# A change to a kernel

A Trainium2 kernel in raw Bass. Each change is traced through the code before it is run; then its result is given, and at the end why.

## The inputs

From the reference program:

~~~python
kernel_name = 'mk_hybrid_d1_jaxref_r8_fc5d6f'
~~~

The reference program's inputs, by name, type and shape:

~~~text
L0_attn_a_x: float32 [1, 2048, 128]
L0_attn_a_adaptive_scale: float32 [16]
L0_attn_a_Wq: float32 [1024, 128]
L0_attn_a_bq: float32 [1024]
L0_attn_a_Wk: float32 [1024, 128]
L0_attn_a_bk: float32 [1024]
L0_attn_a_Wv: float32 [1024, 128]
L0_attn_a_bv: float32 [1024]
L0_attn_a_Wo: float32 [128, 1024]
L0_attn_a_bo: float32 [128]
L0_attn_a_gamma: float32 [128]
L0_attn_a_beta: float32 [128]
L0_attn_b_w_aq: float32 [128, 8, 128]
L0_attn_b_w_ak: float32 [128, 8, 128]
L0_attn_b_w_av: float32 [128, 8, 128]
L0_attn_b_w_ao: float32 [8, 128, 128]
L0_ffn_W1: float32 [128, 512]
L0_ffn_b1: float32 [512]
L0_ffn_W2: float32 [512, 128]
L0_ffn_b2: float32 [128]
~~~

## The kernel

This version passes the check below. Parts that the changes do not touch are left out, as marked.

~~~python
from contextlib import ExitStack
import numpy as np
import concourse.bass as bass
from concourse import mybir
F32 = mybir.dt.float32
F32R = mybir.dt.float32r
F16 = mybir.dt.float16
I32 = mybir.dt.int32
ALU = mybir.AluOpType
ACT = mybir.ActivationFunctionType
X_AXIS = mybir.AxisListType.X
P = 128
T = 2048
D = 128
TILES = T // P
BLK = 512
BLOCKS = T // BLK
BT = BLK // P
EPS = 1e-5
HA, DA = 16, 64
SCALE_A = DA ** -0.5
ITER_A = HA // 2
# ... lines 23 to 25 left out
SLOTS_A = 4
LAG_A = 3
PR_SLOTS = 3
HEAD_STEPS = (0, 4)
MOVES = 6
RINGS_A = 3
WV_AT = 2 * DA
WCOL = WV_AT + DA
# ... lines 34 to 36 left out
HB, DB = 8, 128
# ... lines 38 to 45 left out
SLOTS_B = 4
PR_SLOTS_B = 3
INTER = 512
CH = INTER // P
SETTLE = [("y", 0), ("y", 1), ("y", 2), ("x", 0), ("x", 1), ("y", 3), ("x", 2), ("x", 3)]
SLOTS_LN = 8
# ... lines 52 to 57 stand in the diff
def ring_items_a(ul, step, first, last):
    hs, qb = divmod(ul, BLOCKS)
    ahead, at = (1, 2 * step + 4) if step < 6 else (2, 2 * step - 12)
# ... lines 61 to 69 left out
    if not (last and hs == 1) and qb < 3 and step in HEAD_STEPS:
        part = HEAD_STEPS.index(step)
# ... lines 72 to 84 left out
    for qb, steps in enumerate(PLAN_B):
        for step, words in enumerate(steps):
# ... lines 87 to 104 left out
    hs, qb = divmod(ul, BLOCKS)
    items = []
    for item in ITEMS_OF_PLAN_B[qb, step]:
# ... lines 108 to 110 left out
        if item[0] in ("turned", "output") and first and ul == 0:
# ... lines 112 to 117 left out
    hs, qb = divmod(ul, BLOCKS)
# ... lines 119 to 121 left out
RING_A = count_items(ring_items_a, UNITS_A, lambda ul: STEPS_A)
RING_A_LAST = count_items(ring_items_a, UNITS_A, lambda ul: STEPS_A, last=True)
LEAD_A = BLOCKS + 2 + 16 + 1 + 4
ROWS_LEAD = BLOCKS + 16
# ... lines 126 to 131 left out
SKIP = 2
END_A = LEAD_A - SKIP + 1 + (ITER_A - 1) * RING_A + RING_A_LAST + 2
# ... lines 134 to 152 left out
    for g, (it, ul, step) in enumerate(PLACES_B):
        items_at[g] = []
        for item in ring_items_b(ul, step, it == 0, it == ITER_B - 1):
# ... lines 156 to 172 left out
    it, ul, step = PLACES_B[g - delay]
    return [(it * 2 + ul // BLOCKS, n, item[1]) for n, item in ITEMS_B[g - delay] if item[0] == "project"]
def build(nc, x, adaptive_scale, Wq, bq, Wk, bk, Wv, bv, Wo, bo, gamma, beta,
          w_aq, w_ak, w_av, w_ao, W1, b1, W2, b2, rope_cos, rope_sin, out):
    ctx = ExitStack()
    with ctx:
        def sb(name, shape, dt=F32):
            return ctx.enter_context(nc.sbuf_tensor(name, shape, dt))
        def pb(name, shape):
            return ctx.enter_context(nc.psum_tensor(name, shape, F32))
        def sem(name):
            return ctx.enter_context(nc.semaphore(name))
        X = sb("X", [P, TILES, D])
        XN = sb("XN", [P, TILES, D])
        XNT = sb("XNT", [P, T])
# ... lines 188 to 204 stand in the diff
        F = sb("F", [P, 2, BLK])
        HS = sb("HS", [P, BLOCKS, BLK], F16)
        LS = sb("LS", [P, BLOCKS, BLK], F16)
        score0 = sb("score0", [P, HA])
        biases = sb("biases", [P, HA])
        bias_squares = sb("bias_squares", [P, HA])
        qk_sums = sb("qk_sums", [P, HA])
        qk_parts = sb("qk_parts", [P, 2, HA])
        qk_bound = sb("qk_bound", [P, 2, HA])
        qk_exp = sb("qk_exp", [P, 2, HA])
        qk_up = sb("qk_up", [P, 2, HA])
        qk_down = sb("qk_down", [P, 2, HA])
# ... lines 217 to 225 stand in the diff
        rowmask = sb("rowmask", [BT, BT, P])
        bo_b = sb("bo_b", [P, D])
        gamma_b = sb("gamma_b", [P, D])
        beta_b = sb("beta_b", [P, D])
        b2_b = sb("b2_b", [P, D])
# ... lines 231 to 240 left out
        ones_f = sb("ones_f", [P, P])
# ... lines 242 to 258 left out
        sraw = F[:, 1, P:P + HA]
        WH, WL = (SHARED[:, i * HA * WCOL // 2:(i + 1) * HA * WCOL // 2].bitcast(F16).rearrange(
            "p (h c) -> p h c", c=WCOL) for i in range(2))
        QKB = SHARED[:, HA * WCOL:HA * WCOL + HA]
        wo_at = HA * WCOL + HA
        WoT = SHARED[:, wo_at:wo_at + 8 * D].rearrange("p (j c) -> p j c", c=D)
        A2 = SHARED[:, wo_at + 8 * D:wo_at + 8 * D + T].rearrange("p (t c) -> p t c", c=D)
# ... lines 266 to 274 stand in the diff
        VBS = PAB[:, :].bitcast(F16).rearrange("p (a t c) -> p a t c", a=2, c=VB)
        w_scaled = PAB[:, half_ab:2 * half_ab].rearrange("p (h c) -> p h c", c=P)
        bv_wide = PAB[:, 0:8 * P].rearrange("p (j c) -> p j c", c=P)
        PRA = [PR[:, 0, :], PR[:, 1, :], VF[:, :, :].rearrange("p a q -> p (a q)")]
        PRB = [PR[:, 0, 0:BLK], PR[:, 0, BLK:2 * BLK], PBUF[:, 4 * BLK:5 * BLK]]
        PAH = PBUF[:, 0:2 * BLK].bitcast(F16).rearrange("p (s q) -> p s q", s=SLOTS_B)
        PAL = PBUF[:, 2 * BLK:4 * BLK].bitcast(F16).rearrange("p (s q) -> p s q", s=SLOTS_B)
# ... lines 282 to 290 left out
        RING = [pb(f"RING{i}", [P, BLK]) for i in range(2)]
        OO = pb("OO", [P, 2 * BLK])
        O = [OO[:, 0:BLK], OO[:, BLK:2 * BLK]]
        RING3 = [RING[0], RING[1], O[1]]
        QUARTER = [ST[i // 2][:, (i % 2) * BLK:(i % 2 + 1) * BLK] for i in range(4)]
        SB = [QUARTER[0], QUARTER[1]]
        OB = [(O[0], QUARTER[2]), (O[1], QUARTER[2])]
        TURN_B = [O[0], QUARTER[0], QUARTER[1], O[0]]
        RING3B = [RING[0], RING[1], QUARTER[3]]
# ... lines 300 to 303 left out
        fw_in = sem("fw_in")
        consts = sem("consts")
# ... lines 306 to 311 stand in the diff
        p_low_ready_b = sem("p_low_ready_b")
        vb_high = sem("vb_high")
# ... lines 314 to 327 left out
        wt_put = sem("wt_put")
# ... lines 329 to 335 left out
        wt_act = sem("wt_act")
# ... lines 337 to 352 left out
        bweights = sem("bweights")
# ... lines 354 to 360 left out
        def phase(n):
            s = Phase()
            s.ring_put = sem(f"ring_put_{n}")
            s.ring_taken = sem(f"ring_taken_{n}")
# ... lines 365 to 374 left out
        sa, sbb = phase("a"), phase("b")
# ... lines 376 to 378 left out
        def move_queries(eng, hs, blk):
            q = slice(blk * BLK, (blk + 1) * BLK)
            high, low = HS[:, blk, :], LS[:, blk, :]
            for dst, src in ((QL16[hs][0:DA, q], high[0:DA, :]), (QL16[hs][DA:P, q], low[0:DA, :]),
                             (QH16[hs][DA:P, q], high[0:DA, :])):
                eng.dma_start(dst, src).then_inc(parts_moved[blk], 16)
        def move_keys(eng, hs, blk, moved):
            q = slice(blk * BLK, (blk + 1) * BLK)
            high, low = HS[:, blk, :], LS[:, blk, :]
            for dst, src in ((KH16[hs][0:DA, q], high[DA:P, :]), (KH16[hs][DA:P, q], high[DA:P, :]),
                             (KL16[hs][DA:P, q], low[DA:P, :])):
                eng.dma_start(dst, src).then_inc(moved[blk], 16)
        block = ctx.enter_context(nc.Block())
        @block.sync
        def _(sp):
            xin = x[0].rearrange("(t p) c -> p t c", p=P)
            for b in range(BLOCKS):
                sp.dma_start(X[:, b * BT:(b + 1) * BT, :], xin[:, b * BT:(b + 1) * BT, :]).then_inc(x_in[b], 16)
            sp.dma_start(wqk_raw[0:DA, :, :], Wq.rearrange("(h d) c -> d h c", d=DA)).then_inc(w_in, 16)
            sp.dma_start(wqk_raw[DA:P, :, :], Wk.rearrange("(h d) c -> d h c", d=DA)).then_inc(w_in, 16)
            sp.dma_start(braw[:, 0:DA], bq.rearrange("(h d) -> h d", d=DA)).then_inc(w_in, 16)
            sp.dma_start(braw[:, DA:P], bk.rearrange("(h d) -> h d", d=DA)).then_inc(w_in, 16)
            sp.dma_start(sraw, adaptive_scale.partition_broadcast(P)).then_inc(w_in, 16)
            sp.dma_start(wv_raw, Wv.rearrange("(j p) c -> p j c", p=P)).then_inc(vw_in, 16)
            sp.dma_start(wo_raw, Wo.rearrange("p (j c) -> p j c", c=P)).then_inc(vw_in, 16)
            sp.dma_start(bv_col[:, :], bv.rearrange("(j p) -> p j", p=P), allow_slow_non_contiguous=True
                         ).then_inc(vw_in, 16)
            for dst, src in ((bo_b, bo), (gamma_b, gamma), (beta_b, beta), (b2_b, b2)):
                sp.dma_start(dst[:, :], src.partition_broadcast(P)).then_inc(c_in, 16)
            sp.dma_start(b1c[:, :], b1.rearrange("(j p) -> p j", p=P), allow_slow_non_contiguous=True
                         ).then_inc(fw_in, 16)
            sp.dma_start(W1s[:, :], W1).then_inc(fw_in, 16)
            sp.dma_start(W2s[:, :, :], W2.rearrange("(j p) n -> p j n", p=P)).then_inc(fw_in, 16)
            wait(sp, wt_put, 8)
# ... lines 413 to 418 stand in the diff
                sp.wait_ge(sa.ring_taken, blk + 1)
                move_keys(sp, 0, blk, keys_lead)
            for blk in range(1, BLOCKS):
                move_queries(sp, 0, blk)
            for g in range(ITER_A * G_A):
                head = g // STEPS_A // BLOCKS
                for n, item in ITEMS_A[g]:
                    if item[0] == "project":
                        sp.wait_ge(sa.ring_taken, n + 1)
                        wait(sp, sa.scores, head * BLOCKS * STEPS_A)
                        move_keys(sp, (head + 1) % 2, item[1], parts_moved)
                        move_queries(sp, (head + 1) % 2, item[1])
# ... lines 431 to 437 stand in the diff
                sp.dma_start(oout[:, b * BT:(b + 1) * BT, :], X[:, b * BT:(b + 1) * BT, :]).then_inc(out_done, 16)
            wait(sp, out_done, 16 * BLOCKS)
        @block.gpsimd
        def _(pool):
            tick = [0]
            def link(ins):
                tick[0] += 1
                ins.then_inc(pchain, 1)
                pool.wait_ge(pchain, tick[0])
# ... lines 447 to 465 left out
            for i in range(4):
                pool.wait_ge(wh_ready, i + 1)
                pool.tensor_tensor(WL[:, i * 4:i * 4 + 4, 0:P], w_scaled[:, i * 4:i * 4 + 4, :],
                                   WH[:, i * 4:i * 4 + 4, 0:P], ALU.subtract).then_inc(wl_ready, 1)
# ... lines 470 to 472 left out
            pool.tensor_tensor(bv_wide, bv_col[:, :].unsqueeze(2).broadcast_to((P, 8, P)),
                               vup[:, 0:1].unsqueeze(2).broadcast_to((P, 8, P)), ALU.mult).then_inc(bv_ready, 1)
# ... lines 475 to 482 left out
            pool.tensor_tensor(XN[:, :, :], XN[:, :, :], bo_b[:, :].unsqueeze(1).broadcast_to((P, TILES, D)),
                               ALU.add).then_inc(xbo, 1)
            pool.tensor_tensor(X[:, :, :], X[:, :, :], beta_b[:, :].unsqueeze(1).broadcast_to((P, TILES, D)),
                               ALU.add).then_inc(xbo, 1)
# ... lines 487 to 489 left out
            def scale_weights_b(head):
                pool.wait_ge(b_scaled, 1)
                pool.tensor_tensor(wb_tmp[:, head % 2, 0:2 * DB].rearrange("p (a c) -> p a c", c=DB),
                                   WQKB[:, head, :, :],
# ... lines 494 to 499 stand in the diff
                pool.tensor_tensor(WLB[:, head, :], wb_tmp[:, head % 2, :], WHB[:, head, :], ALU.subtract
                                   ).then_inc(wb_low, 1)
# ... lines 502 to 511 left out
            def add_b2(r, b):
                pool.wait_ge(xn_ready, (1 + 2 * r) * BLOCKS + b + 1)
                a = X[:, b * BT:(b + 1) * BT, :]
                pool.tensor_tensor(a, a, b2_b[:, :].unsqueeze(1).broadcast_to((P, BT, D)), ALU.add).then_inc(xb2, 1)
            half = DB // 2
            pool.wait_ge(wb_low, 1)
            for part, src in enumerate((WHB, WLB)):
                two = src[:, 0, 0:2 * DB].rearrange("p (a c) -> p a c", c=DB)
                pool.tensor_copy(swapped_b[:, part, :, 0:half], two[:, :, half:DB])
                pool.tensor_copy(swapped_b[:, part, :, half:DB], two[:, :, 0:half]).then_inc(swapped_ready, 1)
            for b in range(BLOCKS):
                add_b2(0, b)
            def rope_sum_b(j, item, f, swap):
                pool.wait_ge(sbb.ring_taken, item + 1)
                pool.tensor_tensor(f, f, swap, ALU.add).then_inc(sbb.rope_summed, 1)
            def low_b(hs, j, index, f):
                q = slice(j // 2 * BLK, (j // 2 + 1) * BLK)
                high, low = ((QH16, QL16), (KH16, KL16))[j % 2]
# ... lines 530 to 540 left out
            for g, (it, ul, step) in enumerate(PLACES_B):
# ... lines 542 to 544 left out
                pool.tensor_tensor(PAL[:, g % SLOTS_B, c0:BLK], PRB[g % PR_SLOTS_B][:, c0:BLK],
                                   PAH[:, g % SLOTS_B, c0:BLK], ALU.subtract).then_inc(p_low_ready_b, 1)
# ... lines 547 to 558 left out
        def _(act):
# ... lines 560 to 564 left out
            def transposed_block(n, bank):
                act.wait_ge(xnt_put, n + 1)
                b = n % BLOCKS
                act.activation(XNT[:, b * BLK:(b + 1) * BLK], bank, ACT.Copy).then_inc(xnt_ready, 1)
# ... lines 569 to 582 left out
            for half in range(2):
                act.activation(PAB[:, half * 8 * P:(half + 1) * 8 * P].rearrange("p (h c) -> p h c", c=P),
                               wqk_raw[:, half * 8:half * 8 + 8, :], ACT.Square, scale=16.0).then_inc(squared, 1)
# ... lines 586 to 588 left out
            def high_block(n, bank):
                act.wait_ge(xnt_put, n + 1)
                q = slice(n % BLOCKS * BLK, (n % BLOCKS + 1) * BLK)
                act.activation(XH[:, q], bank[:, :], ACT.Copy).then_inc(xh_ready, 1)
# ... lines 593 to 598 left out
            for b in range(2):
                high_block(2 + b, O[b])
                act.wait_ge(sa.ring_taken, b + 1)
                move_keys(act, 0, b, keys_lead)
            act.wait_ge(vscale_ready, 2)
            for i in range(2):
                act.wait_ge(wt_put, 4 + i + 1)
                act.activation(WH[:, i * 8:(i + 1) * 8, WV_AT:WCOL], QUARTER[i].rearrange("p (a c) -> p a c", c=DA),
                               ACT.Copy, scale=vup[:, 0:1]).then_inc(wv_high, 1)
            for i in range(2):
# ... lines 609 to 618 stand in the diff
                act.wait_ge(sa.scores, g + 1)
                head = u // BLOCKS
                scale = exp_scale[:, head:head + 1]
                act.activation(PRA[g % PR_SLOTS], ST[step % 2][:, :], ACT.Exp, scale=scale)
# ... lines 623 to 628 stand in the diff
                wait(act, ffn_put, r * BLOCKS + b - 1)
                act.activation(HID[b % 2][:, j, :], QUARTER[j], ACT.Relu, bias=b1c[:, j:j + 1]
                               ).then_inc(hid_ready, 1)
# ... lines 632 to 634 left out
            def high_weights_b(head):
                act.wait_ge(wb_put, head + 1)
                act.activation(WHB[:, head, :], wb_tmp[:, head % 2, :], ACT.Copy).then_inc(wb_high, 1)
# ... lines 638 to 672 left out
            def high_part_b(hs, j, index, scores_before, f):
# ... lines 674 to 676 left out
                high = (QH16, KH16)[j % 2]
                act.activation(high[hs][:, q], f, ACT.Copy).then_inc(sbb.high_ready, 1)
            def values_high_b(hs, part, bank, item):
                act.wait_ge(sbb.ring_put, item + 1)
                act.activation(VBS[:, hs, part * BT:(part + 1) * BT, V1B_AT:V2B_AT],
                               bank[:, :].rearrange("p (t c) -> p t c", c=DB), ACT.Copy).then_inc(vb_high, 1)
# ... lines 683 to 708 left out
            for g, (it, ul, step) in enumerate(PLACES_B):
# ... lines 710 to 712 left out
                scale = exp_scale_b[:, head:head + 1]
# ... lines 714 to 741 left out
        def _(dve):
            tick = [0]
            def link(ins):
                ins.then_inc(chain, 1)
                tick[0] += 1
                dve.wait_ge(chain, tick[0])
# ... lines 748 to 826 left out
            def power_of_two():
# ... lines 828 to 831 left out
                dve.tensor_scalar(vup[:, :].bitcast(I32), vexp[:, :].bitcast(I32), -1.0, float(204 << 23),
                                  ALU.mult, ALU.add).then_inc(vscale_ready, 1)
                dve.tensor_scalar(vdown[:, :].bitcast(I32), vexp[:, :].bitcast(I32), 1.0, float(50 << 23),
                                  ALU.mult, ALU.add).then_inc(vscale_ready, 1)
            def low_block(count, b, bank):
                dve.wait_ge(xh_ready, count)
                q = slice(b * BLK, (b + 1) * BLK)
                dve.tensor_tensor(XL[:, q], bank[:, :], XH[:, q], ALU.subtract).then_inc(xnt_ready, 1)
            scale_heads()
            for i in range(4):
                dve.wait_ge(wt_put, i + 1)
                dve.tensor_tensor(w_scaled[:, i * 4:i * 4 + 4, :].rearrange("p h (a c) -> p h a c", c=DA),
                                  QUARTER[i].rearrange("p (h a c) -> p h a c", a=2, c=DA),
                                  qk_table[:, i * 4:i * 4 + 4, :].unsqueeze(3).broadcast_to((P, 4, 2, DA)),
                                  ALU.mult).then_inc(wt_dve, 1)
            power_of_two()
            def take_projected_a(head, blk, bank, item):
                dve.wait_ge(sa.ring_put, item + 1)
# ... lines 850 to 854 left out
                dve.scalar_tensor_tensor(LS[:, blk, :], bank[:, :], bias, HS[:, blk, :],
                                         ALU.add, ALU.subtract).then_inc(sa.ring_taken, 1)
            def take_values_a(hs, half, bank, item):
                dve.wait_ge(sa.ring_put, item + 1)
# ... lines 859 to 861 left out
                dve.tensor_tensor(vp[:, :, V2_AT:VCOL], vf, vp[:, :, V1_AT:V2_AT], ALU.subtract
                                  ).then_inc(sa.ring_taken, 1)
            def take_max(s, bank, item, qt, c, width, chunks, last, unit):
                dve.wait_ge(s.ring_put, item + 1)
                dve.reduce_max(maxes[:, qt, c:c + 1], bank[:, 0:width], X_AXIS).then_inc(s.ring_taken, 1)
                if last:
                    dve.wait_ge(s.ring_taken, item + 1)
# ... lines 869 to 871 left out
            def take_max_a(bank, item, i, unit):
                dve.wait_ge(sa.ring_put, item + 1)
                dve.reduce_max(maxes[:, i // BLOCKS, i % BLOCKS:i % BLOCKS + 1], bank[:, :], X_AXIS
                               ).then_inc(sa.ring_taken, 1)
                if i == 15:
                    dve.wait_ge(sa.ring_taken, item + 1)
# ... lines 878 to 880 left out
            def take_rows(s, bank, item, dst, lift):
                dve.wait_ge(s.ring_put, item + 1)
                rows = bank[0:BT, 0:P].unsqueeze(1).broadcast_to((BT, BT, P))
                dve.scalar_tensor_tensor(dst.rearrange("p (a c) -> p a c", c=P), rows, lift, rowmask[:, :, :],
# ... lines 885 to 905 stand in the diff
                if part == 0:
                    link(dve.tensor_scalar(b_exp[:, :].bitcast(I32), b_bound[:, :].bitcast(I32), 1, 0x7F800000,
                                           ALU.arith_shift_right, ALU.bitwise_and))
                elif part == 1:
                    dve.tensor_scalar(b_up[:, :].bitcast(I32), b_exp[:, :].bitcast(I32), -1.0, float(199 << 23),
                                      ALU.mult, ALU.add)
                elif part == 2:
                    link(dve.tensor_scalar(b_down[:, :].bitcast(I32), b_exp[:, :].bitcast(I32), 1.0,
                                           float(55 << 23), ALU.mult, ALU.add))
# ... lines 915 to 929 stand in the diff
                o = O[0][:, 0:BT * V2_AT].rearrange("p (q c) -> p q c", c=V2_AT)
                link(dve.reciprocal(rden[:, :], o[:, :, 0]))
                dve.tensor_tensor(A2[:, qb * BT:(qb + 1) * BT, hs * DA:(hs + 1) * DA], o[:, :, V1_AT:V2_AT],
                                  rden[:, :].unsqueeze(2).broadcast_to((P, BT, DA)), ALU.mult
# ... lines 934 to 948 left out
            for c in range(BLOCKS):
# ... lines 950 to 952 left out
                if c == 1:
                    dve.wait_ge(c_in, 64)
                    dve.wait_ge(bo_put, 1)
                    dve.tensor_tensor(bo_b[:, :], bo_b[:, :], QUARTER[2][:, 0:D], ALU.add).then_inc(bo_ready, 1)
            take_rows(sa, RING3[ROWS_LEAD % 3], ROWS_LEAD, QH16[0][0:BT, 0:BLK], lifts[0:BT, 0:1])
            for half in range(2):
                n = VALUES_LEAD[half]
                take_values_a(0, half, RING3[n % 3], n)
# ... lines 961 to 976 stand in the diff
                        bound_heads_b(bank, n)
                    elif item[0] == "max":
# ... lines 979 to 985 left out
                    elif item[0] == "values":
                        take_values_a((head + 1) % 2, item[1], bank, n)
# ... lines 988 to 994 stand in the diff
                    if what == "x":
                        a = X[:, b * BT:(b + 1) * BT, :]
                        dve.wait_ge(y_ready, b + 1)
                        link(dve.tensor_tensor(a, a, XN[:, b * BT:(b + 1) * BT, :], ALU.add))
                    else:
                        dve.wait_ge(sa.ring_taken, END_A if b == 3 else END_A - 2)
# ... lines 1001 to 1007 left out
            normalise_a(UNITS_A - 1, ITER_A * UNITS_A)
            settle(3)
# ... lines 1010 to 1016 stand in the diff
            scale_and_shift(BLOCKS + 5)
            scale_and_shift(BLOCKS + 6)
# ... lines 1019 to 1026 left out
            def take_projected_b(j, bank, item, index):
                dve.wait_ge(sbb.ring_put, item + 1)
# ... lines 1029 to 1034 left out
                dve.tensor_tensor(SWAP[half:P, s, :], r[0:half, :], SIN[half:P, q], ALU.mult
                                  ).then_inc(sbb.ring_taken, 1)
# ... lines 1037 to 1047 left out
            def take_values_b(hs, part, bank, item, count):
                dve.wait_ge(vb_high, count)
                v = VBS[:, hs, part * BT:(part + 1) * BT, :]
                dve.tensor_tensor(v[:, :, V2B_AT:VB], bank[:, :].rearrange("p (t c) -> p t c", c=DB),
                                  v[:, :, V1B_AT:V2B_AT], ALU.subtract).then_inc(sbb.ring_taken, 1)
# ... lines 1053 to 1058 left out
            def take_block_b(b):
                for i in range(2):
                    j, item = 2 * b + i, PROJECT_AT[b] + 2 * i
                    q = slice(b * BLK, (b + 1) * BLK)
                    dve.wait_ge(sbb.ring_put, item + 1)
                    wait(dve, sbb.operands_ready, j - 3)
                    dve.tensor_tensor(F_LEAD[j % 4], RING3B[item % 3][:, :], COS[:, q], ALU.mult
                                      ).then_inc(sbb.ring_taken, 1)
                    dve.wait_ge(sbb.ring_put, item + 2)
                    dve.tensor_tensor(SWAP_LEAD[j % 4], RING3B[(item + 1) % 3][:, :], SIN[:, q], ALU.mult
                                      ).then_inc(sbb.ring_taken, 1)
# ... lines 1070 to 1076 left out
            dve.wait_ge(bweights, 16 * 6)
# ... lines 1078 to 1100 left out
            def take_settled(b, bank, item):
                dve.wait_ge(sbb.ring_put, item + 1)
                dve.tensor_copy(XNT[:, b * BLK:(b + 1) * BLK], bank[:, :]).then_inc(sbb.ring_taken, 1)
            for g, (it, ul, step) in enumerate(PLACES_B):
# ... lines 1105 to 1107 left out
                if place == 1:
                    dve.wait_ge(sbb.ring_taken, output_of_last_head_b(1) + 1)
# ... lines 1110 to 1115 left out
                for n, item in ITEMS_B[g]:
# ... lines 1117 to 1125 left out
                        take_rows(sbb, bank, n, MROW[0:BT, item[1] % 2, :], lifts_b[0:BT, h:h + 1])
                    elif item[0] == "project":
                        take_projected_b(item[1], bank, n, (head + 1) * 2 * BLOCKS + item[1])
# ... lines 1129 to 1146 stand in the diff
            for b in range(BLOCKS):
                take_ffn(1, b)
        @block.tensor
        def _(pe):
# ... lines 1151 to 1156 left out
            pe.transpose(RING[1][:, 0:HA], braw, ident[0:HA, 0:HA]).then_inc(bias_put, 1)
            for i in range(8):
# ... lines 1159 to 1174 left out
                src = (wqk_raw, wqk_raw, wqk_raw, wqk_raw, wv_raw, wv_raw, wo_raw, wo_raw)[i]
                at = (i if i < 4 else i % 2) * 4
# ... lines 1177 to 1179 left out
            def claim(s, item):
                wait(pe, s.ring_taken, item - 2)
            def claim_a(item):
                wait(pe, sa.ring_taken, item - RINGS_A + 1)
            def project_a(blk, item, head):
# ... lines 1185 to 1190 left out
                pe.matmul(bank[:, :], WH[:, head, 0:P], XL[:, q], start=False, stop=True).then_inc(sa.ring_put, 1)
            def values_a(half, item, head):
# ... lines 1193 to 1201 left out
                ins.then_inc(sa.ring_put, 1)
            def max_a(unit, i, item):
# ... lines 1204 to 1209 left out
                at = qb * BLK + qt * P
                pe.matmul(RING3[item % 3][:, :], QL16[head % 2][:, at:at + P], KH16[head % 2][:, c * BLK:(c + 1) * BLK],
                          start=True, stop=True).then_inc(sa.ring_put, 1)
            def rows_a(item, unit):
                claim_a(item)
                pe.wait_ge(sa.max_ready, unit + 1)
# ... lines 1216 to 1223 stand in the diff
                pe.wait_ge(s.max_ready, unit + 1)
                pe.transpose(bank[0:BT, 0:P], negmax[:, :], ident[:, :]).then_inc(s.ring_put, 1)
            def turned(s, bank, item, src, units_done):
                claim(s, item)
                pe.wait_ge(s.fourth_taken, units_done)
                pe.wait_ge(s.o_taken, units_done)
# ... lines 1230 to 1241 stand in the diff
                project_a(blk, blk, 0)
                pe.wait_ge(xn_ready, 2 + blk + 1)
                turn_block(2 + blk, 2 + blk, O[blk])
# ... lines 1245 to 1249 left out
            for c in range(BLOCKS):
# ... lines 1251 to 1255 left out
                if c == 1:
                    pe.wait_ge(wt_act, 2)
# ... lines 1258 to 1266 left out
            def pv_a(g, j):
# ... lines 1268 to 1274 left out
                for qt in range(BT):
                    at = j * BLK + qt * P
                    high, low = PA[:, step % SLOTS_A, at:at + P], PB[:, step % SLOTS_A, at:at + P]
                    o = O[0][:, qt * V2_AT:(qt + 1) * V2_AT]
                    pe.matmul(o, high, v[:, 0:V2_AT], start=(m == 0 and qt == 0), stop=False, skip_group_check=True)
                    pe.matmul(o[:, V1_AT:V2_AT], high, v[:, V2_AT:VCOL], start=False, stop=False,
                              skip_group_check=True)
                    ins = pe.matmul(o, low, v[:, 0:V2_AT], start=False, stop=(m == TILES - 1),
                                    skip_group_check=True)
                if j == 1:
# ... lines 1285 to 1295 stand in the diff
                for i in range(BT):
                    ins = pe.transpose(RING3[item % 3][:, i * P:(i + 1) * P], A2[:, qb * BT + i, :], ident[:, :])
                ins.then_inc(sa.ring_put, 1)
# ... lines 1299 to 1310 left out
            rows_item, turned_item = ROWS_LEAD, None
            def ring_item_a(n, item, u):
# ... lines 1313 to 1325 left out
                elif item[0] == "turned":
                    turned_a(n, (qb - 1) % BLOCKS, u)
                    turned_item = n
                else:
                    output_a(n, turned_item, (u - 1) // UNITS_A)
            for g in range(ITER_A * G_A):
                u, step = divmod(g, STEPS_A)
                head, qb = divmod(u, BLOCKS)
                if step == 0:
                    pe.wait_ge(sa.ring_taken, rows_item + 1)
# ... lines 1336 to 1413 left out
            def max_b(hs, qb, i, c, bank, item, head):
# ... lines 1415 to 1418 left out
                at = qb * BLK + i * P
# ... lines 1420 to 1426 left out
            def project_lead(b):
                pe.wait_ge(xnt_ready, 2 * BLOCKS + b + 1)
                q = slice(b * BLK, (b + 1) * BLK)
                for i in range(2):
# ... lines 1431 to 1434 left out
                    high, low = swapped_b[:, 0, i, :], swapped_b[:, 1, i, :]
# ... lines 1436 to 1481 left out
            def pv_b(g, half):
                it, ul, step = PLACES_B[g]
                hs, qb = divmod(ul, BLOCKS)
                if half == 0:
                    if step == 0:
                        pe.wait_ge(sbb.ring_taken, VALUES_OF_B[it * 2 + hs] + 1)
# ... lines 1488 to 1490 left out
                for qt in range(max(2 * half, step - BT * qb), 2 * half + 2):
                    if step == 0 and qt == 3:
                        wait(pe, sbb.fourth_taken, it * UNITS_B + ul)
                    bank, at = (OB[ul % 2][0], qt * V2B_AT) if qt < 3 else (OB[ul % 2][1], 0)
                    o = bank[:, at:at + V2B_AT]
                    tile = slice(qt * P, (qt + 1) * P)
                    high, low = PAH[:, g % SLOTS_B, tile], PAL[:, g % SLOTS_B, tile]
# ... lines 1498 to 1505 left out
            def settled_b(item, b):
# ... lines 1507 to 1510 left out
                ins.then_inc(sbb.ring_put, 1)
            turned_item_b = None
            def ring_item_b(n, item, it, ul):
# ... lines 1514 to 1527 left out
                elif item[0] == "turned":
                    turned(sbb, bank, n, AB, it * UNITS_B + ul)
                    turned_item_b = n
# ... lines 1531 to 1537 stand in the diff
                    scores_b(1)
                    for i, (qt, c) in enumerate(max_items_b(1)):
                        n = ROWS_LEAD_B + 1 + i
                        max_b(0, 1, qt, c, RING3B[n % 3], n, 0)
                    rows(sbb, RING3B[(LEAD_B - 1) % 3], LEAD_B - 1, 1)
# ... lines 1543 to 1559 left out
                    pv_b(g, half)
            n = END_B
            pe.wait_ge(sbb.ring_taken, settled_item_b(1) + 1)
# ... lines 1563 to 1569 stand in the diff
            for j in range(CH):
                hidden_part(1, 1, j)
            ffn_out(1, 0)
# ... lines 1573 to 1603 left out
~~~

## The check

Each version is built for the chip and then run in the instruction-level simulator with its race detector on. The run must end, and the outputs must be finite and agree with the reference within bounds. A version can fail by a data race, a semaphore race, a deadlock, NaN or inf, wrong values, a read of memory that it has not written, or a refusal by the build. The simulator fills memory that was never written with NaN and refuses most reads of bytes that still belong to an earlier tile. The race detector takes semaphore waits and drains, with what follows from them, as order. Queue order serves between TensorE's matmuls and transposes, except in the row-tile case below; on another engine it does not order a compute instruction's write after an earlier compute instruction's read, whatever the distance. It also counts as data races, when nothing orders them, two engines on one PSUM bank and 32-partition quadrant, reads included; two matmuls from different row tiles of one tiling mode into one bank and quadrant; and two Pool instructions in which different Q7 cores both read or both write the same 16 partitions, the cores being counted from each operand's start partition. A wait on an engine's compute instruction covers its earlier compute instructions. Most reads of SBUF or PSUM bytes last written under another tensor's name are refused, padding included.

## Change 1, to the kernel above

~~~diff
--- before.py
+++ after.py
@@ -52,6 +52,9 @@
 LIFT = float(np.log(2.0 ** 8))
 ROW_UNIT = 2.0 ** 15
 LIFT_B = float(np.log(2.0 ** 4))
+OUT_B = 3 * HB
+OUT_A = 4 * HB
+SCALES_B = 4 * HB + 1
 def steps_b(qb):
     return BT * (qb + 1)
 G_B = 2 * sum(steps_b(q) for q in range(BLOCKS))
@@ -188,17 +191,18 @@
         VP = sb("VP", [P, 2, TILES, VCOL], F16)
         PAB = sb("PAB", [P, TILES * VB])
         PBUF = sb("PBUF", [P, 3 * 2 * BLK])
-        WHB = sb("WHB", [P, HB, 3 * DB], F16)
-        WLB = sb("WLB", [P, HB, 3 * DB], F16)
-        wb_tmp = sb("wb_tmp", [P, 2, 3 * DB])
+        WHB = sb("WHB", [P, HB, 4 * DB], F16)
+        WLB = sb("WLB", [P, HB, 4 * DB], F16)
+        wb_tmp = sb("wb_tmp", [P, 2, 4 * DB])
         swapped_b = sb("swapped_b", [P, 2, 2, DB], F16)
-        b_sums = sb("b_sums", [P, 3 * HB])
-        b_bound = sb("b_bound", [P, 3 * HB])
-        b_exp = sb("b_exp", [P, 3 * HB])
-        b_up = sb("b_up", [P, 3 * HB])
-        b_down = sb("b_down", [P, 3 * HB])
+        b_sums = sb("b_sums", [P, SCALES_B])
+        b_bound = sb("b_bound", [P, SCALES_B])
+        b_exp = sb("b_exp", [P, SCALES_B])
+        b_up = sb("b_up", [P, SCALES_B])
+        b_down = sb("b_down", [P, SCALES_B])
         exp_scale_b = sb("exp_scale_b", [P, HB])
         lifts_b = sb("lifts_b", [P, HB])
+        back_b = sb("back_b", [P, HB])
         RAW = sb("RAW", [P, 4 * HA * DA])
         PR = sb("PR", [P, 2, 2 * BLK])
         VF = sb("VF", [P, 2, BLK])
@@ -217,9 +221,12 @@
         qk_table = sb("qk_table", [P, HA, 2])
         exp_scale = sb("exp_scale", [P, HA])
         lifts = sb("lifts", [P, HA])
-        AT = sb("AT", [P, BLK])
+        ATH = sb("ATH", [P, BLK], F16)
+        ATL = sb("ATL", [P, BLK], F16)
+        WOH = sb("WOH", [P, 8, D], F16)
+        WOL = sb("WOL", [P, 8, D], F16)
         AB = sb("AB", [P, BT, DB])
-        SHARED = sb("SHARED", [P, max(HA * WCOL + HA + 8 * D + T, 2 * T + HB * D)])
+        SHARED = sb("SHARED", [P, max(HA * WCOL + HA + 8 * D + T, 2 * T)])
         W1s = sb("W1s", [P, INTER])
         W2s = sb("W2s", [P, CH, D])
         ident = sb("ident", [P, P])
@@ -266,9 +273,9 @@
         XH, XL = XNT[:, 0:T // 2].bitcast(F16), XNT[:, T // 2:T].bitcast(F16)
         COS = SHARED[:, 0:T]
         SIN = SHARED[:, T:2 * T]
-        WAO = SHARED[:, 2 * T:2 * T + HB * D].rearrange("p (h c) -> p h c", c=D)
         WQKB = RAW[:, 0:HB * 2 * DB].rearrange("p (h a c) -> p h a c", a=2, c=DB)
         WVB = RAW[:, HB * 2 * DB:HB * 3 * DB].rearrange("p (h c) -> p h c", c=DB)
+        WAOB = RAW[:, HB * 3 * DB:HB * 4 * DB].rearrange("p (h c) -> p h c", c=DB)
         half_ab = SLOTS_A * BLK
         PA = PAB[:, 0:half_ab].bitcast(F16).rearrange("p (s q) -> p s q", s=SLOTS_A)
         PB = PAB[:, half_ab:2 * half_ab].bitcast(F16).rearrange("p (s q) -> p s q", s=SLOTS_A)
@@ -306,6 +313,8 @@
         b_squared = sem("b_squared")
         b_summed = sem("b_summed")
         b_scaled = sem("b_scaled")
+        wo_high = sem("wo_high")
+        wo_low = sem("wo_low")
         wb_put = sem("wb_put")
         wb_high = sem("wb_high")
         wb_low = sem("wb_low")
@@ -413,6 +422,7 @@
             sp.dma_start(WQKB[:, :, 0, :], w_aq).then_inc(bweights, 16)
             sp.dma_start(WQKB[:, :, 1, :], w_ak).then_inc(bweights, 16)
             sp.dma_start(WVB, w_av).then_inc(bweights, 16)
+            sp.dma_start(WAOB, w_ao.rearrange("h d m -> d h m")).then_inc(bweights, 16)
             sp.wait_ge(sa.ring_taken, 1)
             move_queries(sp, 0, 0)
             for blk in range(2, BLOCKS):
@@ -431,7 +441,6 @@
             wait(sp, sa.ring_taken, END_A)
             sp.dma_start(COS, rope_cos).then_inc(bweights, 16)
             sp.dma_start(SIN, rope_sin).then_inc(bweights, 16)
-            sp.dma_start(WAO, w_ao.rearrange("h d m -> d h m")).then_inc(bweights, 16)
             oout = out[0].rearrange("(t p) c -> p t c", p=P)
             for b in range(BLOCKS):
                 wait(sp, x_ready, BLOCKS + b + 1)
@@ -494,6 +503,9 @@
                                    b_up[:, 2 * head:2 * head + 2].unsqueeze(2).broadcast_to((P, 2, DB)), ALU.mult)
                 at = 2 * HB + head
                 pool.tensor_tensor(wb_tmp[:, head % 2, 2 * DB:3 * DB], WVB[:, head, :],
+                                   b_up[:, at:at + 1].broadcast_to((P, DB)), ALU.mult)
+                at = OUT_B + head
+                pool.tensor_tensor(wb_tmp[:, head % 2, 3 * DB:4 * DB], WAOB[:, head, :],
                                    b_up[:, at:at + 1].broadcast_to((P, DB)), ALU.mult).then_inc(wb_put, 1)
             def low_weights_b(head):
                 pool.wait_ge(wb_high, head + 1)
@@ -609,10 +621,14 @@
                 act.wait_ge(wt_put, 6 + i + 1)
                 act.activation(WoT[:, i * 4:i * 4 + 4, :], QUARTER[2 + i].rearrange("p (a c) -> p a c", c=P),
                                ACT.Copy, scale=vdown[:, 0:1]).then_inc(wt_act, 1)
-            act.wait_ge(bweights, 48)
-            for i in range(3):
+            act.wait_ge(wt_act, 2)
+            act.activation(VF[:, :, :].rearrange("p a q -> p (a q)"), WoT.rearrange("p j c -> p (j c)"), ACT.Square,
+                           scale=float(np.sqrt(D))).then_inc(b_squared, 1)
+            act.wait_ge(bweights, 64)
+            for i in range(4):
                 part = slice(i * 8 * DB, (i + 1) * 8 * DB)
-                act.activation(PBUF[:, part], RAW[:, part], ACT.Square, scale=float(np.sqrt(D))).then_inc(b_squared, 1)
+                dst = PBUF[:, part] if i < 3 else wb_tmp[:, :, :].rearrange("p a c -> p (a c)")
+                act.activation(dst, RAW[:, part], ACT.Square, scale=float(np.sqrt(D))).then_inc(b_squared, 1)
             for g in range(ITER_A * G_A):
                 u, step = divmod(g, STEPS_A)
                 wait(act, p_low_ready, g - PR_SLOTS + 1)
@@ -623,6 +639,9 @@
                 wait(act, sa.pv, g - SLOTS_A + 1)
                 act.activation(PA[:, step % SLOTS_A, :], ST[step % 2][:, :], ACT.Exp, scale=scale
                                ).then_inc(sa.exps, 1)
+                if (u, step) == (4, 0):
+                    act.wait_ge(b_scaled, 1)
+                    act.activation(WOH[:, :, :], WoT, ACT.Copy, scale=b_up[:, OUT_A:OUT_A + 1]).then_inc(wo_high, 1)
             def relu(r, b, j):
                 n = (r * BLOCKS + b) * CH + j
                 act.wait_ge(hid_put, n + 1)
@@ -885,21 +904,23 @@
                                          ALU.add, ALU.mult).then_inc(s.ring_taken, 1)
             def take_turned(s, bank, item):
                 dve.wait_ge(s.ring_put, item + 1)
-                dve.tensor_copy(AT[:, :], bank[:, :]).then_inc(s.ring_taken, 1)
-            def take_turned_b(bank, item, head):
-                dve.wait_ge(sbb.ring_put, item + 1)
-                at = 2 * HB + head
-                dve.tensor_scalar(AT[:, :], bank[:, :], b_down[:, at:at + 1], None, ALU.mult
-                                  ).then_inc(sbb.ring_taken, 1)
+                link(dve.tensor_copy(ATH[:, :], bank[:, :]))
+                dve.tensor_tensor(ATL[:, :], bank[:, :], ATH[:, :], ALU.subtract).then_inc(s.ring_taken, 1)
             def sum_squares_b(i):
                 dve.wait_ge(b_squared, i + 1)
-                src = PBUF[:, i * 8 * DB:(i + 1) * 8 * DB].rearrange("p (h c) -> p h c", c=DB)
-                dve.tensor_reduce(b_sums[:, i * 8:(i + 1) * 8], src, X_AXIS, ALU.add).then_inc(b_summed, 1)
+                if i == 0:
+                    dve.tensor_reduce(b_sums[:, OUT_A:OUT_A + 1], VF[:, :, :].rearrange("p a q -> p (a q)"), X_AXIS,
+                                      ALU.add).then_inc(b_summed, 1)
+                else:
+                    i -= 1
+                    src = PBUF[:, i * 8 * DB:(i + 1) * 8 * DB] if i < 3 else wb_tmp[:, :, :].rearrange("p a c -> p (a c)")
+                    dve.tensor_reduce(b_sums[:, i * 8:(i + 1) * 8], src.rearrange("p (h c) -> p h c", c=DB), X_AXIS,
+                                      ALU.add).then_inc(b_summed, 1)
             def bound_heads_b(bank, item):
                 dve.wait_ge(sa.ring_put, item + 1)
                 qk = 2 * HB
                 dve.tensor_scalar(b_bound[:, 0:qk], bank[:, 0:qk], 4.0, 1e35, ALU.max, ALU.min)
-                dve.tensor_scalar(b_bound[:, qk:3 * HB], bank[:, qk:3 * HB], 1e-30, 1e35, ALU.max, ALU.min
+                dve.tensor_scalar(b_bound[:, qk:SCALES_B], bank[:, qk:SCALES_B], 1e-30, 1e35, ALU.max, ALU.min
                                   ).then_inc(sa.ring_taken, 1)
                 dve.wait_ge(sa.ring_taken, item + 1)
             def scale_heads_b(part):
@@ -915,15 +936,19 @@
                 else:
                     down = b_down[:, 0:2 * HB].rearrange("p (h a) -> p h a", a=2)
                     up = b_up[:, 0:2 * HB].rearrange("p (h a) -> p h a", a=2)
+                    dve.tensor_tensor(back_b[:, :], b_down[:, 2 * HB:3 * HB], b_down[:, OUT_B:OUT_B + HB], ALU.mult)
                     dve.scalar_tensor_tensor(exp_scale_b[:, :], down[:, :, 0], 1.0 / DB, down[:, :, 1], ALU.mult,
                                              ALU.mult)
                     dve.scalar_tensor_tensor(lifts_b[:, :], up[:, :, 0], LIFT_B * DB, up[:, :, 1], ALU.mult,
                                              ALU.mult).then_inc(b_scaled, 1)
-            def take_output(s, bank, item, acc, qb):
+            def take_output(s, bank, item, acc, qb, back):
                 dve.wait_ge(s.ring_put, item + 1)
-                a = acc[:, qb * BT:(qb + 1) * BT, :]
-                dve.tensor_tensor(a, a, bank[:, :].rearrange("p (a c) -> p a c", c=D),
-                                  ALU.add).then_inc(s.ring_taken, 1)
+                a = acc[:, qb * BT:(qb + 1) * BT, :].rearrange("p a c -> p (a c)")
+                dve.scalar_tensor_tensor(a, bank[:, :], back, a, ALU.mult, ALU.add).then_inc(s.ring_taken, 1)
+            def split_wo():
+                dve.wait_ge(wo_high, 1)
+                dve.scalar_tensor_tensor(WOL[:, :, :], WoT, b_up[:, OUT_A:OUT_A + 1], WOH[:, :, :], ALU.mult,
+                                         ALU.subtract).then_inc(wo_low, 1)
             def normalise_a(ul, units_done):
                 hs, qb = divmod(ul, BLOCKS)
                 dve.wait_ge(sa.pv, units_done * STEPS_A)
@@ -961,16 +986,20 @@
                 for i in (2 * half, 2 * half + 1):
                     n = MAX_LEAD[i]
                     take_max_a(RING3[n % 3], n, i, 1)
+            sum_squares_b(0)
             dve.wait_ge(xbo, 2)
+            back_a = b_down[:, OUT_A:OUT_A + 1]
             for g in range(ITER_A * G_A):
                 u, step = divmod(g, STEPS_A)
                 head, qb = divmod(u, BLOCKS)
                 if step == LAG_A and u:
                     normalise_a((u - 1) % UNITS_A, u)
-                if u == 2 and step in (5, 6, 7):
-                    sum_squares_b(step - 5)
+                if u == 2 and step in (4, 5, 6, 7):
+                    sum_squares_b(step - 3)
                 if u == 3 and step >= 4:
                     scale_heads_b(step - 4)
+                if (u, step) == (4, 2):
+                    split_wo()
                 for n, item in ITEMS_A[g]:
                     bank = RING3[n % 3]
                     if item[0] == "total":
@@ -988,7 +1017,7 @@
                     elif item[0] == "turned":
                         take_turned(sa, bank, n)
                     else:
-                        take_output(sa, bank, n, XN, (qb - 1) % BLOCKS)
+                        take_output(sa, bank, n, XN, (qb - 1) % BLOCKS, back_a)
             def settle(*places):
                 for i in places:
                     what, b = SETTLE[i]
@@ -1010,7 +1039,7 @@
             take_turned(sa, RING3[(END_A - 2) % 3], END_A - 2)
             settle(4)
             scale_and_shift(BLOCKS + 3)
-            take_output(sa, RING3[(END_A - 1) % 3], END_A - 1, XN, BLOCKS - 1)
+            take_output(sa, RING3[(END_A - 1) % 3], END_A - 1, XN, BLOCKS - 1, back_a)
             settle(5)
             scale_and_shift(BLOCKS + 4)
             settle(6)
@@ -1129,18 +1158,19 @@
                     elif item[0] == "values":
                         take_values_b(1 - hs, item[1], bank, n, (head + 1) * BLOCKS + item[1] + 1)
                     elif item[0] == "turned":
-                        take_turned_b(bank, n, head if qb else head - 1)
+                        take_turned(sbb, bank, n)
                     elif item[0] == "settled":
                         take_settled(item[1], bank, n)
                     else:
-                        take_output(sbb, bank, n, X, (qb - 1) % BLOCKS)
+                        h = head if qb else head - 1
+                        take_output(sbb, bank, n, X, (qb - 1) % BLOCKS, back_b[:, h:h + 1])
             n = END_B
             dve.wait_ge(sbb.ring_taken, n)
             last_ln(2)
             normalise_b(UNITS_B - 1, ITER_B * G_B)
-            take_turned_b(RING3B[n % 3], n, HB - 1)
+            take_turned(sbb, RING3B[n % 3], n)
             normalise(4 * BLOCKS + 2, 2)
-            take_output(sbb, RING3B[(n + 1) % 3], n + 1, X, BLOCKS - 1)
+            take_output(sbb, RING3B[(n + 1) % 3], n + 1, X, BLOCKS - 1, back_b[:, HB - 1:HB])
             dve.wait_ge(sbb.ring_taken, n + 2)
             last_ln(3)
             normalise(4 * BLOCKS + 3, 3)
@@ -1216,8 +1246,8 @@
                 pe.transpose(RING3[item % 3][0:BT, 0:P], negmax[:, :], ident[:, :]).then_inc(sa.ring_put, 1)
             def total_b(item):
                 claim_a(item)
-                pe.wait_ge(b_summed, 3)
-                pe.matmul(RING3[item % 3][:, 0:3 * HB], ones_f[:, :], b_sums[:, :], start=True, stop=True
+                pe.wait_ge(b_summed, 5)
+                pe.matmul(RING3[item % 3][:, 0:SCALES_B], ones_f[:, :], b_sums[:, :], start=True, stop=True
                           ).then_inc(sa.ring_put, 1)
             def rows(s, bank, item, unit):
                 claim(s, item)
@@ -1230,12 +1260,18 @@
                 for i in range(BT):
                     ins = pe.transpose(bank[:, i * P:(i + 1) * P], src[:, i, :], ident[:, :])
                 ins.then_inc(s.ring_put, 1)
-            def output(s, bank, item, w, turned_item):
+            def output_parts(bank, high, low):
+                for i in range(BT):
+                    o, q = bank[:, i * D:(i + 1) * D], slice(i * P, (i + 1) * P)
+                    pe.matmul(o, ATH[:, q], high, start=True, stop=False)
+                    pe.matmul(o, ATH[:, q], low, start=False, stop=False)
+                    ins = pe.matmul(o, ATL[:, q], high, start=False, stop=True)
+                return ins
+            def output(s, bank, item, head, turned_item):
                 claim(s, item)
                 pe.wait_ge(s.ring_taken, turned_item + 1)
-                for i in range(BT):
-                    ins = pe.matmul(bank[:, i * D:(i + 1) * D], AT[:, i * P:(i + 1) * P], w, start=True, stop=True)
-                ins.then_inc(s.ring_put, 1)
+                w = slice(3 * DB, 4 * DB)
+                output_parts(bank, WHB[:, head, w], WLB[:, head, w]).then_inc(s.ring_put, 1)
             pe.wait_ge(vscale_ready, 2)
             for blk in range(2):
                 pe.wait_ge(xnt_ready, blk + 1)
@@ -1285,11 +1321,9 @@
                     ins.then_inc(sa.pv, 1)
             def output_a(item, turned_item, pair):
                 claim_a(item)
+                pe.wait_ge(wo_low, 1)
                 pe.wait_ge(sa.ring_taken, turned_item + 1)
-                for i in range(BT):
-                    ins = pe.matmul(RING3[item % 3][:, i * D:(i + 1) * D], AT[:, i * P:(i + 1) * P], WoT[:, pair, :],
-                                    start=True, stop=True)
-                ins.then_inc(sa.ring_put, 1)
+                output_parts(RING3[item % 3], WOH[:, pair, :], WOL[:, pair, :]).then_inc(sa.ring_put, 1)
             def turned_a(item, qb, units_done):
                 claim_a(item)
                 pe.wait_ge(a2_ready, units_done)
@@ -1531,7 +1565,7 @@
                 elif item[0] == "settled":
                     settled_b(n, item[1])
                 else:
-                    output(sbb, bank, n, WAO[:, head if qb else head - 1, :], turned_item_b)
+                    output(sbb, bank, n, head if qb else head - 1, turned_item_b)
             for g, (it, ul, step) in enumerate(PLACES_B):
                 if g == 0:
                     scores_b(0)
@@ -1563,7 +1597,7 @@
             hidden_part(1, 0, 0)
             turned(sbb, RING3B[n % 3], n, AB, ITER_B * UNITS_B)
             hidden_part(1, 0, 1)
-            output(sbb, RING3B[(n + 1) % 3], n + 1, WAO[:, HB - 1, :], n)
+            output(sbb, RING3B[(n + 1) % 3], n + 1, HB - 1, n)
             hidden_part(1, 0, 2)
             pe.wait_ge(sbb.ring_taken, n + 2)
             hidden_part(1, 0, 3)
~~~

### Trace

1. The hunks in order.
 - Constants: OUT_B=24, OUT_A=32, SCALES_B=33.
 - Buffers: WHB, WLB and wb_tmp grow to 4*DB. The b_* tiles grow to 33 columns. back_b, ATH, ATL, WOH and WOL are added and AT is dropped. SHARED loses WAO.
 - WAOB becomes a view of RAW[3072:4096].
 - Semaphores wo_high and wo_low are added.
 - SP: the w_ao load moves next to the early bweights loads.
 - Pool: a third product goes into wb_tmp.
 - ACT: a square of WoT into VF, four squares of RAW, and WOH at (4,0).
 - DVE: a split of the turned block, five sums, back_b, take_output with a factor, and split_wo.
 - PE: total_b waits for 5, and output matmuls run in three parts.

2. Shapes. `WHB` is [128,8,512]. `wb_tmp` is 2*512 = 1024 columns, which equals 8*DB, so the fourth square fits. RAW has 4*16*64 = 4096 columns and WAOB ends at 8*4*128 = 4096. SHARED was the larger of 6160 and 5120, and is now the larger of 6160 and 4096, so it is unchanged. Growth is 2+2+1 KiB for WHB, WLB and wb_tmp, plus 4 KiB for WOH and WOL, plus about 0.2 KiB. ATH and ATL together equal the old AT. The total cannot be formed, because many allocations are left out.

3. Does the early w_ao load overwrite live bytes? RAW's last quarter is plausibly wo_raw. SP issues the load after `wait(sp, wt_put, 8)`, which covers all eight groups of weight transposes, the two of wo_raw among them. Other readers of that quarter are not printed. Aliases of it in left-out lines cannot be judged.

4. Counts of bweights. There were three early loads and three late ones; now there are four and two. `act.wait_ge(bweights, 64)` needs all four early ones, since COS and SIN come only after END_A. `dve.wait_ge(bweights, 16 * 6)` still means all six. No partial count is met by other increments.

5. Sums. ACT increments b_squared first for WoT, then four times. `sum_squares_b(0)` waits for 1, and u=2 steps 4..7 call indices 1..4, waiting for 2..5. With `i -= 1` they fill columns 0:8, 8:16, 16:24 and 24:32, and OUT_A is column 32. All 33 columns are written, and `total_b` waits for 5. Bounds cover 0:16 and 16:33. wb_tmp is read at (2,7), and Pool first overwrites it after `pool.wait_ge(b_scaled, 1)`, which DVE raises later.

6. VF is also PRA[2]. Can ACT's Exp at g=2 overwrite VF while DVE still sums it? `wait(act, p_low_ready, g - PR_SLOTS + 1)` asks for 0 at g=2, so it gives no order. The remaining route is `act.wait_ge(sa.scores, 3)`. The lead has 4+2+16+1+4 = 27 ring items, 0..26, so the loop starts at 27. Steps 0 and 1 carry maxima 4..7 of the next unit, at least four items, so at least 27..30. Claiming item 30 waits for ring_taken 28, the first take inside DVE's loop, which follows `sum_squares_b(0)`. A wait on that increment covers the earlier reduce. The step 0 wait on rows_item suggests that scores of step g are issued in iteration g, which puts scores of g=2 behind item 30. The scores line itself is left out, so this order is likely but not fully printed.

7. WoT's order. `act.wait_ge(wt_act, 2)` covers ACT's own writes of WoT before the square, which matters because queue order alone does not make a read safe. COS later overwrites this part of SHARED only after END_A; DVE has by then waited for wo_high, which also covers ACT's read.

8. Can split_wo deadlock? ACT at (4,0) waits for b_scaled, which DVE raises at (3,7). DVE at (4,2) waits for wo_high. ACT at g=32 needs scores, plus pv up to count 29, and PE reaches those through items DVE takes before (4,2). An output needs both heads of a pair, so the first belongs to u=5, after DVE's wo_low. The waits form no cycle.

9. DVE scalars. b_up is written in part 1, and the linked write of b_down in part 2 covers it. back_b is multiplied after that link, and many later links and waits on DVE stand before its first use in phase B. VectorE needs such waits or an explicit drain: the Trainium skill warns that the DRAIN after every DVE op does not make a same-engine read-after-write safe.

10. The turned block. `link(dve.tensor_copy(ATH...))` completes before ATL reads ATH. ring_taken rises on ATL, and PE waits for turned_item+1. Could DVE overwrite ATH while PE still reads the previous one? The next turned transposes stand after the previous output on PE's queue, and DVE waits for their ring_put, so the earlier matmuls are covered.

11. PSUM groups. Each i in output_parts issues start, middle, stop before the next i. The Trainium skill's PSUM page says a first-flag matmul clears bits over the bank but leaves data, so finished column groups survive. All operands are fp16 with K=128, N=128.

12. Scale algebra. The up exponent plus the down exponent is 199+55 = 254, so the product is 1. Phase A's output is multiplied by b_down[OUT_A], cancelling WOH's factor. In phase B, AB keeps the V factor and the weights carry OUT_B's, and back_b multiplies both down factors. Typical scaled wo is near 0.125, wao near 0.35, and the hard bound is about 45, so high and low halves lose nothing important.

13. WHB columns 384:512 of a head. Pool's wb_put rises on the last of its three products, ACT copies all 512, and Pool subtracts all 512. The output of a head follows that head's projections, which need the same low parts. The head index `head if qb else head - 1` selects the same head in the weight and in back_b.

14. Weighing. No certain fault was found. The riskiest new access is DVE's read of VF against ACT's Exp at g=2; the claim of item 30 through `wait(pe, sa.ring_taken, item - RINGS_A + 1)` closes it, given the likely place of the scores. Left-out aliases of RAW and the space total remain as smaller doubts. A pass is the forecast.

Verdict before the run: it passes the check (chance of passing: 75 in 100).

### Result

The version passed the check. It also gave the right result on a Trainium2 chip.

## Why change 1 passed

A near version failed with a data race:

~~~text
RaceCondition: Single-core race (core 0)
READ(SHARED) without proper synchronization with prior op WRITE(SHARED) which is Activation instruction #40, but this READ is only synchronized with Activation instructions through #30.
Prior Instruction I-3518 : ACT Activation wait:S[wt_put]>=7 out=[dt.float32@SHARED_set+3088:[[6160, 128], [1, 512]]] in=[dt.float32@ST1_set:[[1024, 128], [1, 512]], 0, dt.float32@vdown_set:[[1, 128], [1, 1]], 0] func=ActivationFunctionType.Copy  update:S[wt_act]++1
[cut]
~~~

From that version to this one:

~~~diff
--- before.py
+++ after.py
@@ -622,4 +622,5 @@
                 act.activation(WoT[:, i * 4:i * 4 + 4, :], QUARTER[2 + i].rearrange("p (a c) -> p a c", c=P),
                                ACT.Copy, scale=vdown[:, 0:1]).then_inc(wt_act, 1)
+            act.wait_ge(wt_act, 2)
             act.activation(VF[:, :, :].rearrange("p a q -> p (a q)"), WoT.rearrange("p j c -> p (j c)"), ACT.Square,
                            scale=float(np.sqrt(D))).then_inc(b_squared, 1)
~~~

The easiest place to break was ACT reading its own output. Two copies fill `WoT`, each ending in `.then_inc(wt_act, 1)`. The added `ACT.Square` into `VF` then reads all of `WoT` on the same engine. `act.wait_ge(wt_act, 2)`, directly before it, orders that read after both copies.

The near version differs only by lacking that wait. Its message names a prior ACT write at `SHARED_set+3088`, 512 wide, waiting `wt_put` >= 7. This is the first copy: `wo_at` = 16*192 + 16 = 3088, and 6 + 0 + 1 = 7. The reader was synchronized only through Activation #30, while this write is #40. The part of the message shown does not name the reader. It is the square: the only differing line stands directly before it, and the other printed readers of `WoT` come after waits that already cover both copies.

The deciding rule comes from the message: an earlier place on ACT's queue does not order a read after a write. The Trainium skill's Vector engine page measured the same kind of stale read on trn2, including a ScalarE accumulator output used as the next op's `scale`. No chip run of this exact pair without its wait is shown. The version with the wait passed in the simulator and on the chip.

The trace in hindsight. The forecast was right. Step 7 decided it: it quotes `act.wait_ge(wt_act, 2)` and says queue order alone does not make the read safe. Step 14 ranked the `VF` access higher, but the near run failed on `WoT`.

False in step 7: "COS later overwrites this part of SHARED". `COS` is columns 0:2048; `WoT` is 3088:4112, so `SIN` (2048:4096) overwrites all of it but the last 16 columns. Both loads follow END_A.

False in step 12: "the hard bound is about 45". When floor(log2) of the sum is even, the halved exponent lets a scaled weight come just under 64.

Step 6 rested on the unprinted scores line, step 3 on unprinted aliases, step 2 on an unformed space total. The pass settles these doubts for the simulator's check.

To carry over. When a change adds an ACT instruction that reads what earlier ACT instructions wrote, look for a wait that covers all of those writes, or an explicit drain, before the read.
